# A change to a kernel

A Trainium2 kernel in raw Bass. Each change is traced through the code before it is run; then its result is given, and at the end why.

## The inputs

From the reference program:

~~~python
kernel_name = 'mk_macaron_d1_jaxref_r4_12f82f'
_drawn_inputs = setup_inputs
def setup_inputs(seed: int=0):
    np.random.seed(seed)
    _w = jnp.asarray
    def _L0_attn_setup():
        import jax, jax.numpy as jnp
        import numpy as np
        import math
        B, T, E, H = (4, 512, 256, 16)
        D = E // H
        rng = jax.random.key(seed)
        k1, k2, k3, k4, k5 = jax.random.split(rng, 5)
        scale_w = 1.0 / math.sqrt(E)
        return {'query': jax.random.normal(k1, (B, T, E), jnp.float32), 'key': jax.random.normal(k2, (B, T, E), jnp.float32), 'value': jax.random.normal(k3, (B, T, E), jnp.float32), 'in_proj_weight': jax.random.normal(k4, (3 * E, E), jnp.float32) * scale_w, 'out_proj_weight': jax.random.normal(k5, (E, E), jnp.float32) * scale_w}
    _L0_attn_in = _L0_attn_setup()
    def _L0_ffn_setup():
        import jax, jax.numpy as jnp
        import numpy as np
        E = 8
        K = 2
        D = 256
        B, N = (4, 1024)
        DC = 128
        key = jax.random.key(seed)
        ks = jax.random.split(key, 6)
        x = jax.random.normal(ks[0], (B, N, D), jnp.float32)
        cond = jax.random.normal(ks[1], (B, N, DC), jnp.float32)
        mask = jnp.ones((B, N), jnp.float32)
        W_shared = jax.random.normal(ks[2], (D, D), jnp.float32) * 0.02
        W_expert = jax.random.normal(ks[3], (D, D), jnp.float32) * 0.02
        W_gate = jax.random.normal(ks[4], (D, E - 1), jnp.float32) * 0.02
        bias = jnp.zeros((D,), jnp.float32)
        return dict(x=x, cond=cond, mask=mask, W_shared=W_shared, W_expert=W_expert, W_gate=W_gate, bias=bias)
    _L0_ffn_in = _L0_ffn_setup()
    _d = {'L0_attn_query': _L0_attn_in['query'], 'L0_attn_key': _L0_attn_in['key'], 'L0_attn_value': _L0_attn_in['value'], 'L0_attn_in_proj_weight': _L0_attn_in['in_proj_weight'], 'L0_attn_out_proj_weight': _L0_attn_in['out_proj_weight'], 'L0_ffn_cond': _L0_ffn_in['cond'], 'L0_ffn_mask': _L0_ffn_in['mask'], 'L0_ffn_W_shared': _L0_ffn_in['W_shared'], 'L0_ffn_W_expert': _L0_ffn_in['W_expert'], 'L0_ffn_W_gate': _L0_ffn_in['W_gate'], 'L0_ffn_bias': _L0_ffn_in['bias']}
    _x0 = _d['L0_attn_query']
    _d['L0_attn_query'] = jax.random.normal(jax.random.fold_in(jax.random.key(seed), 1), (8, 1024, 256), dtype=_x0.dtype)
    del _x0
    return _d
def setup_inputs(seed=0):
    import zlib
    import numpy as np
    out = dict(_drawn_inputs(seed))
    spreads = {'L0_ffn_bias': (0.0, 0.1)}
    factors = {}
    for name, (base, spread) in spreads.items():
        noise = np.random.default_rng([zlib.crc32(name.encode()), seed]).standard_normal(out[name].shape)
        drawn = base * np.exp(spread * noise) if base else spread * noise
        out[name] = jnp.asarray(drawn.astype(out[name].dtype))
    for name, factor in factors.items():
        out[name] = (out[name] * factor).astype(out[name].dtype)
    return out
~~~

## The kernel

This version passes the check below. Parts that the changes do not touch are left out, as marked.

~~~python
from contextlib import ExitStack
import concourse.bass as bass
from concourse import mybir
F32 = mybir.dt.float32
F32R = mybir.dt.float32r
BF16 = mybir.dt.bfloat16
ALU = mybir.AluOpType
ACT = mybir.ActivationFunctionType
AX = mybir.AxisListType
P = 128
B, T, E = 8, 1024, 256
H, D = 16, 16
NEXP = 7
EPS = 1e-5
CHUNK = 512
TPC = CHUNK // P
NCHUNK = B * T // CHUNK
KC = E // P
GH = 4
NG = B * H // GH
GPB = H // GH
KT = T // P
BANK = 512
YL = E + NEXP + 1
W_QK, W_V, W_SH, W_EX, W_OUT = 0, 2 * E, 3 * E, 4 * E, 4 * E + YL
WCOLS = W_OUT + E
W_FFN, W_QKV, W_PROJ = slice(W_SH, W_OUT), slice(W_QK, W_SH), slice(W_OUT, WCOLS)
HALF = P // 2
TERMS = ((0, 0), (0, 1), (1, 0))
# ... lines 30 to 55 stand in the diff
    [(7, 0, 512, 0)],
    [(6, 0, 512, 0)],
    [(5, 0, 512, 0)],
    [(4, 0, 512, 0)],
    [(2, 0, 384, 0), (0, 0, 128, 384)],
    [(6, 512, 384, 0), (4, 512, 128, 384)],
# ... lines 62 to 70 stand in the diff
    def sb(self, name, shape, dt=F32):
        return self.ctx.enter_context(self.nc.sbuf_tensor(name, shape, dt))
    def sem(self, name):
        return self.ctx.enter_context(self.nc.semaphore(name))
class Chain:
    def __init__(self, eng, sem, base):
        self.eng, self.sem, self.base, self.n = eng, sem, base, 0
    def __call__(self, ins):
        ins.then_inc(self.sem, 1)
        self.n += 1
        self.eng.wait_ge(self.sem, self.base + self.n)
class Hold:
    COLS = 8
    def __init__(self, ar):
        self.dve_out = ar.sb("hold_dve", [P, self.COLS])
        self.pool_out = ar.sb("hold_pool", [P, self.COLS])
    def dve(self, dve, col):
        dve.memset(self.dve_out[:, col:col + 1], 0.0)
    def pool(self, pool, col, zero):
        pool.tensor_tensor(self.pool_out[:, col:col + 1], zero[:, 0:1], zero[:, 1:2], ALU.add)
def project(pe, out, lh, ll, rh, rl):
    terms = [(a[ch], b[ch]) for ch in range(KC) for a, b in ((lh, rh), (lh, rl), (ll, rh))]
    for n, (a, b) in enumerate(terms):
        last = pe.matmul(out, a, b, start=(n == 0), stop=(n == len(terms) - 1))
    return last
def pairs(eng, lo, hi, step):
    if (hi - lo) % 2:
        step(lo)
        lo += 1
    with loop(eng, 0, (hi - lo) // 2) as r:
        for k in range(2):
            step(r * 2 + (lo + k))
def turns(eng, lo, hi, step):
    if (hi - lo) % 2:
        step(lo, lo % 2)
        lo += 1
    with loop(eng, 0, (hi - lo) // 2) as r:
        for k in range(2):
            step(r * 2 + (lo + k), (lo + k) % 2)
def loop(eng, lo, hi):
    return eng.bass.Fori(lo, hi, engines=(eng.engine,), hint_back_edge=True)
GATE_LINKS = 10
class Ffn:
    def __init__(self, ar, name, w, banks, zero, col=0):
        self.w, self.banks, self.hold = w, banks, ar.hold
        sb, sem = (lambda n, s, d=F32: ar.sb(f"{name}_{n}", s, d)), (lambda n: ar.sem(f"{name}_{n}"))
        self.stats = sb("stats", [P, TPC, 6])
        self.mv = sb("mv", [P, TPC, 2])
        self.veps = sb("veps", [P, TPC])
        self.nmean = sb("nmean", [P, TPC])
        self.zero, self.col = zero, col
        self.rstd = sb("rstd", [P, TPC])
        self.nbias = sb("nbias", [P, TPC])
        self.xn = sb("xn", [P, TPC, E])
        self.xh = sb("xh", [P, KC, CHUNK], F32R)
        self.xl = sb("xl", [P, KC, CHUNK], F32R)
        self.bn_done = sem("bn_done")
        self.mv_ready = sem("mv_ready")
        self.pool_chain = sem("pool_chain")
        self.xn_ready = sem("xn_ready")
        self.t_ready = sem("t_ready")
        self.xh_ready = sem("xh_ready")
        self.xl_ready = sem("xl_ready")
    def dve_stats(self, dve, k, t, x):
        dve.bn_stats(self.stats[:, t, :], x[:, t, :]).then_inc(self.bn_done, 1)
    def dve_aggregate(self, dve, k, first=False):
        dve.wait_ge(self.bn_done, k * TPC + TPC)
        if not first:
            dve.wait_ge(self.xn_ready, k * TPC)
        self.hold.dve(dve, self.col)
        for t in range(TPC):
            dve.bn_aggr(self.mv[:, t, :], self.stats[:, t, :]).then_inc(self.mv_ready, 1)
    def pool_rstd(self, pool, k, mhalf, first=False):
        ch = Chain(pool, self.pool_chain, k * 4)
        pool.wait_ge(self.mv_ready, k * TPC + TPC)
        if not first:
            pool.wait_ge(self.xn_ready, k * TPC)
        pool.tensor_tensor(self.nmean[:], self.zero[:], self.mv[:, :, 0], ALU.subtract).then_inc(self.pool_chain, 1)
        ch.n += 1
        ch(pool.tensor_scalar(self.veps[:], self.mv[:, :, 1], EPS, None, ALU.add))
        ch(pool.tensor_tensor(self.rstd[:], self.veps[:], mhalf[:], ALU.pow))
        pool.tensor_tensor(self.nbias[:], self.nmean[:], self.rstd[:], ALU.mult).then_inc(self.pool_chain, 1)
    def act_normalise(self, act, k, x, first=False, tiles=range(TPC)):
# ... lines 154 to 160 left out
    def pe_transpose(self, pe, k, ident, src=None):
        src = self.xn if src is None else src
        for ch in range(KC):
            for t in range(TPC):
                if ch == 0:
                    pe.wait_ge(self.xn_ready, k * TPC + t + 1)
                last = pe.transpose(self.banks["T"][ch][:, t * P:(t + 1) * P],
                                    src[:, t, ch * P:(ch + 1) * P], ident[:])
            last.then_inc(self.t_ready, 1)
    def act_high(self, act, k):
        for ch in range(KC):
            act.wait_ge(self.t_ready, k * KC + ch + 1)
            act.copy(self.xh[:, ch, :], self.banks["T"][ch][:]).then_inc(self.xh_ready, 1)
# ... lines 174 to 183 left out
class Experts:
    def __init__(self, ar, name, w, banks, ln, turns=1):
        self.w, self.banks, self.ln, self.turns = w, banks, ln, turns
        sb, sem = (lambda n, s, d=F32: ar.sb(f"{name}_{n}", s, d)), (lambda n: ar.sem(f"{name}_{n}"))
# ... lines 188 to 220 left out
    def act_tile(self, act, k, t, first=False, turn=0):
# ... lines 222 to 225 left out
    def dve_tile(self, dve, k, t, turn=0):
        dve.wait_ge(self.ffn_ready, k * TPC + t + 1)
        dve.wait_ge(self.xb_ready, k * TPC + t + 1)
        dve.scalar_tensor_tensor(out=self.acc[turn][:, t, :], in0=self.banks["F"][t % 2][0][:, 0:E], scalar=0.5,
                                 in1=self.xb[:, t, :], op0=ALU.mult, op1=ALU.add).then_inc(self.acc_ready, 1)
# ... lines 231 to 236 left out
    def dve_gate(self, dve, k):
# ... lines 238 to 241 left out
        for t in range(TPC):
            last = dve.max(self.top[:, t, :], self.ex[:, t, :])
            if t < TPC - 1:
                last.then_inc(self.gate_chain, 1)
                ch.n += 1
        ch(last)
        ch(dve.tensor_tensor(self.den[:], self.top[:, :, 0], self.top[:, :, 1], ALU.add))
        ch(dve.reciprocal(self.rden[:], self.den[:]))
        ch(dve.tensor_tensor(self.w2[:], self.top[:, :, 0:2], self.rden[:].unsqueeze(2).to_broadcast([P, TPC, 2]), ALU.mult))
        ch(dve.tensor_tensor(self.wsum[:], self.w2[:, :, 0], self.w2[:, :, 1], ALU.add))
        assert ch.n == GATE_LINKS
    def act_exp(self, act, k):
        act.wait_ge(self.gate_chain, k * GATE_LINKS + 2)
        act.activation(self.ex[:, :, 0:NEXP], self.dl[:], ACT.Exp, scale=2.0).then_inc(self.ex_ready, 1)
    def dve_out(self, dve, k, t, out, turn=0):
        if t == 0:
            dve.wait_ge(self.acc_ready, k * TPC + TPC)
        dve.scalar_tensor_tensor(out=out[:, t, :], in0=self.yl[turn][:, t, 0:E], scalar=self.wsum[:, t:t + 1],
                                 in1=self.acc[turn][:, t, :], op0=ALU.mult, op1=ALU.add).then_inc(self.out_ready, 1)
    def pool_xb(self, pool, k, x, hbias, first=False):
        for t in range(TPC):
            if not first:
                pool.wait_ge(self.acc_ready, k * TPC - TPC + t + 1)
            pool.tensor_tensor(self.xb[:, t, :], x[:, t, :], hbias[:], ALU.add).then_inc(self.xb_ready, 1)
# ... lines 266 to 268 left out
class Ahead:
    GROUPS = 2
    STACK = 16 * 2 * 2 * len(TERMS)
    def __init__(self, ar):
        self.qs = [ar.sb(f"qs{n}", [P, PAIRS, T], F32R) for n in range(self.GROUPS)]
        self.ks = [ar.sb(f"ks{n}", [P, PAIRS, T], F32R) for n in range(self.GROUPS)]
        self.mask = ar.sb("mask", [P, BANK])
        self.stacked = [ar.sem(f"stacked{n}") for n in range(NBUF)]
        self.ready = ar.sem("mask_ready")
    def load(self, sp, scratch, i, qs, ks, sem):
        b, gg = i // GPB, i % GPB
        for n, parts in enumerate(TERMS):
            for kind, dst in ((0, qs), (1, ks)):
                src = scratch["qk_b"][bass.ds(b, 1), kind, parts[kind], bass.ds(gg, 1)].rearrange(
                    "a o (g s) d n -> s (a o d) g n", s=2)
                for half in range(2):
                    row = half * HALF + n * D
                    sp.dma_start(dst[row:row + D, :, :].bitcast(F32), src[half]).then_inc(sem, 16)
    def pool_mask(self, pool):
        chain = Chain(pool, self.ready, 0)
        chain(pool.memset(self.mask[:], 0.0))
        diag = self.mask[:, BANK - P:BANK]
        chain(pool.affine_select(out=diag, in_=diag, compare_op=ALU.is_ge, fill=MASKED, base=0,
                                 pattern=[[-1, P]], channel_multiplier=1))
class First:
# ... lines 294 to 302 left out
    def load_num(self, sp, scratch, c):
        for ch in range(KC):
            heads = bass.ds(c // 2 * H + ch * (H // KC), H // KC)
            sp.dma_start(self.num[:, ch, :], scratch["o_rows"][heads, 0:D, bass.ds(c % 2, 1)].rearrange(
                "h d f n -> h d (f n)")).then_inc(self.o_loaded, 16)
    def load_rden(self, sp, scratch, c):
        for ch in range(KC):
            heads = bass.ds(c // 2 * H + ch * (H // KC), H // KC)
            sp.dma_start(self.rden[:, ch, :], scratch["r"][heads, bass.ds(c % 2 * CHUNK, CHUNK)].unsqueeze(1).to_broadcast(
                [H // KC, D, CHUNK])).then_inc(self.o_loaded, 16)
    def load_x1(self, sp, scratch, c):
        sp.dma_start(self.x1[:], scratch["x1"][bass.ds(c, 1)].rearrange("a p t e -> p (a t) e")).then_inc(self.x1_loaded, 16)
def stage_a(nc, psum, const, io, scratch, ahead):
    ident, mhalf, zero, hbias, wh, wl, hold = const
    with ExitStack() as ctx:
        ar = Arena(nc, ctx, hold)
        banks = {"T": psum[0:2], "F": [psum[2:4], psum[4:6]], "Q": psum[6:8]}
# ... lines 320 to 349 left out
        def _(sp):
            def load_weights(names, sem):
                for name in names:
                    src, col = io["weights"][name]
                    n = src.shape[1]
                    sp.dma_start(stage[:, :, col:col + n], src.rearrange("(k p) n -> p k n", p=P)).then_inc(sem, 16)
# ... lines 356 to 386 left out
            for g in range(ahead.GROUPS):
                c = NCHUNK - 1 - ahead.GROUPS + g
                step(c, True, c < NCHUNK - 2)
                ahead.load(sp, scratch, g, ahead.qs[g], ahead.ks[g], ahead.stacked[g])
# ... lines 391 to 421 left out
        def _(act):
            act.preload_act_table(ACT.Exp)
            def high_weights(cols):
                act.copy(wh[:, :, cols], stage[:, :, cols]).then_inc(wh_ready, 1)
# ... lines 426 to 431 left out
            def high(c, j, first):
                kind, i = PROJ[j]
                act.wait_ge(qkv_ready, c * QKV + j + 1)
                if kind == "v":
                    if not first:
                        act.wait_ge(v_stored, c * 16)
                    act.copy(v[:, 2 * i:2 * i + 2, :], proj_bank[j][:].rearrange("p (t e) -> p t e", t=2)).then_inc(qh_ready, 1)
# ... lines 439 to 525 left out
                    low(c - 1, 1)
                if nxt:
                    ln1.dve_low(dve, c + 1)
                if prev:
                    low(c - 1, 2)
                    low(c - 1, 3)
            dve.wait_ge(x_loaded, 16)
            for t in range(TPC):
                ln1.dve_stats(dve, 0, t, x)
            ln1.dve_aggregate(dve, 0, first=True)
            low_weights(W_FFN, 1)
            dve.wait_ge(brow_loaded, 16)
            dve.tensor_scalar(hbias[:], brow[:], 0.5, None, ALU.mult).then_inc(b_ready, 1)
            ln1.dve_low(dve, 0)
            step(FIRST, False, True)
            low_weights(W_QKV, 2)
            low_weights(W_PROJ, 3)
            with loop(dve, 1, NCHUNK - 1) as c:
                step(c, True, True)
            step(NCHUNK - 1, True, False)
            ln2.dve_low(dve, NCHUNK - 1)
            for i in range(NQK):
                low(NCHUNK - 1, i)
        @block.tensor
        def _(pe):
            def qkv(c, js, first=False, last=False):
                th, tl = ln2.whole()
                for j in js:
                    kind, i = PROJ[j]
                    if j == 0:
                        pe.wait_ge(ln2.xl_ready, c * KC + KC)
                        if first:
                            pe.wait_ge(wl_ready, 3)
                    if last:
                        pe.wait_ge(ql_ready, c * NQK)
                        pe.wait_ge(qh_ready, c * QKV)
                    elif j in (0, 2):
                        pe.wait_ge(ffn.yl_ready, c * TPC + TPC + 3 + j // 2)
                        pe.wait_ge(ffn.acc_ready, c * TPC + TPC + 3 + j // 2)
                    elif j == 4 and not first:
                        pe.wait_ge(ql_ready, c * NQK)
                    bank = proj_bank[j]
                    if kind == "qk":
                        cols = slice(W_QK + i * P, W_QK + (i + 1) * P)
                        project(pe, bank[:], [wh[:, ch, cols] for ch in range(KC)], [wl[:, ch, cols] for ch in range(KC)],
                                th, tl).then_inc(qkv_ready, 1)
                    else:
                        cols = slice(W_V, W_V + E)
                        for t in (2 * i, 2 * i + 1):
                            lh, ll = ln2.tile(t)
                            done = project(pe, bank[:, (t % 2) * E:(t % 2 + 1) * E], lh, ll,
                                           [wh[:, ch, cols] for ch in range(KC)], [wl[:, ch, cols] for ch in range(KC)])
                        done.then_inc(qkv_ready, 1)
            def step(c, prev, nxt, prev_first=False):
                if prev and not prev_first:
                    pe.wait_ge(ql_ready, c * NQK - 2 * NQK + 2)
                ffn.pe_tile(pe, c, 0)
                if prev and not prev_first:
                    pe.wait_ge(qh_ready, c * QKV - 2 * QKV + 4)
                ffn.pe_tile(pe, c, 1)
                ffn.pe_tile(pe, c, 2)
                if prev:
                    ln2.pe_transpose(pe, c - 1, ident)
                ffn.pe_tile(pe, c, 3)
                if prev:
                    qkv(c - 1, range(PROJ_EARLY), prev_first)
                if nxt:
                    ln1.pe_transpose(pe, c + 1, ident)
                if prev:
                    qkv(c - 1, range(PROJ_EARLY, QKV), prev_first)
            pe.wait_ge(c_ready, 5)
            ln1.pe_transpose(pe, 0, ident)
            pe.wait_ge(wl_ready, 1)
            step(FIRST, False, True)
            step(1, True, True, True)
            pairs(pe, 2, NCHUNK - 1, lambda c: step(c, True, True))
            step(NCHUNK - 1, True, False)
            ln2.pe_transpose(pe, NCHUNK - 1, ident)
            qkv(NCHUNK - 1, range(QKV), last=True)
def stage_b(nc, psum, const, scratch, ahead, chunk):
# ... lines 606 to 612 stand in the diff
        ones = ar.sb("b_ones", [2, PAIRS, T])
# ... lines 614 to 622 stand in the diff
        den = ar.sb("b_den", [EARLY, T])
        z_ready = ar.sem("b_z_ready")
        ones_ready = ar.sem("b_ones_ready")
        ones_placed = ar.sem("b_ones_placed")
        v_loaded = ar.sem("b_v_loaded")
        vx_ready = ar.sem("b_vx_ready")
        m_tile = ar.sem("b_m_tile")
        m_read = ar.sem("b_m_read")
        m_chain = ar.sem("b_m_chain")
        m_turned = ar.sem("b_m_turned")
        m_out = ar.sem("b_m_out")
        m_placed = [ar.sem(f"b_m_placed{n}") for n in range(NBUF)]
        s_tile = ar.sem("b_s_tile")
        p_ready = ar.sem("b_p_ready")
        p_masked = ar.sem("b_p_masked")
        pv_done = ar.sem("b_pv_done")
        o_out = ar.sem("b_o_out")
        o_stored = [ar.sem(f"b_o_stored{n}") for n in range(2)]
        den_loaded = ar.sem("b_den_loaded")
        r_ready = ar.sem("b_r_ready")
        r_stored = ar.sem("b_r_stored")
        ND = len(DIAG_SLOTS)
        class Group:
            def __init__(self, r, k):
                if isinstance(r, int):
                    r, k = 0, NBUF * r + k
                self.r, self.k, self.buf = r, k, k % NBUF
            def at(self, per, more=0):
                return self.r * (NBUF * per) + (self.k * per + more)
            def turn(self, per, more=0):
                return self.r * per + (self.k // NBUF * per + more)
            def next(self, n):
                return Group(self.r, self.k + n) if not isinstance(self.r, int) else Group(0, self.k + n)
# ... lines 656 to 663 stand in the diff
            return slice(h % 2 * HALF, h % 2 * HALF + n)
        def groups(eng, step):
            step(Group(0, 0), False)
            with loop(eng, 0, (NG - 2) // NBUF) as r:
                for k in range(1, NBUF + 1):
                    step(Group(r, k), False)
            step(Group(0, NG - 1), True)
        assert (NG - 2) % NBUF == 0
        block = ctx.enter_context(nc.Block())
        @block.sync
        def _(sp):
            def load(g):
                ahead.load(sp, scratch, g.at(1) % NG, qs[g.buf], ks[g.buf], stacked[g.buf])
            def load_v(g):
                i = g.at(1)
                b, gg = i // GPB, i % GPB
                sp.dma_start(vin[:], scratch["v_b"][bass.ds(b, 1), :, :, bass.ds(gg, 1)].rearrange(
                    "a k p g n -> p (a k) (g n)")).then_inc(v_loaded, 16)
            def place_ones():
                sp.wait_ge(ones_ready, 1)
                for n in range(NBUF):
                    for half in (0, HALF):
                        sp.dma_start(ks[n][half + SROWS:half + SROWS_M, :, :].bitcast(F32),
                                     ones[:]).then_inc(ones_placed, 16)
            def place_m(g):
                sp.wait_ge(m_out, g.at(1, 1))
                for n, half in enumerate((0, HALF)):
                    sp.dma_start(qs[g.buf][half + SROWS:half + SROWS_M, :, :].rearrange(
                        "r g (i p) -> r (g i) p", p=P).bitcast(F32),
                        mt[n * GH * KT:(n + 1) * GH * KT, :].bitcast(F32)).then_inc(m_placed[g.buf], 16)
            def store(g, half):
                sp.wait_ge(o_out, g.at(2, half + 1))
                sp.dma_start(scratch["o"][bass.ds(g.at(1), 1), :, half].rearrange("a r n -> (a r) n"),
                             o[:, half, :]).then_inc(o_stored[half], 16)
            load_v(Group(0, 0))
            place_ones()
            place_m(Group(0, 0))
            def step(g, last):
                if not last:
                    if not g.first:
                        sp.wait_ge(s_tile, g.at(TILES))
                    load(g.next(2))
                    sp.wait_ge(vx_ready, g.at(1, 1))
                    load_v(g.next(1))
                if last:
                    for half in range(2):
                        sp.wait_ge(o_stored[half], 16 * (NG - GPB))
                    sp.dma_start(den[:], scratch["o_rows"][0:EARLY, D].rearrange("r f n -> r (f n)")).then_inc(den_loaded, 16)
                    chunk.load_num(sp, scratch, 0)
                    chunk.load_x1(sp, scratch, 0)
                if not g.first:
                    store(g.next(-1), 1)
                if last:
                    sp.wait_ge(r_ready, 1)
                    sp.dma_start(scratch["r"][0:EARLY, :], den[:]).then_inc(r_stored, 16)
                else:
                    place_m(g.next(1))
                store(g, 0)
            groups(sp, step)
            sp.wait_ge(r_stored, 16)
            chunk.load_rden(sp, scratch, 0)
            store(Group(0, NG - 1), 1)
            for half in range(2):
                sp.wait_ge(o_stored[half], 16 * NG)
        @block.gpsimd
        def _(pool):
            filled = Chain(pool, ones_ready, 0)
            filled(pool.memset(ones[:], 1.0))
            for n in range(NBUF):
                filled(pool.memset(vx[n][:], 1.0))
            def expand_v(g):
                pool.wait_ge(v_loaded, g.at(16, 16))
                hold.pool(pool, ND, zero)
                pool.tensor_copy(vx[g.buf][:, :, :, 0:D],
                                 vin[:].rearrange("p k (h d) -> p k h d", h=GH)).then_inc(vx_ready, 1)
            def step(g, last):
                for s in DIAG_SLOTS:
# ... lines 741 to 747 stand in the diff
                    if s == LOW_DONE and not last:
                        expand_v(g.next(1))
            expand_v(Group(0, 0))
            groups(pool, step)
        @block.scalar
        def _(act):
            def out_m(g):
                act.wait_ge(m_turned, g.at(1, 1))
# ... lines 756 to 783 stand in the diff
        @block.vector
        def _(dve):
            dve.memset(mparts[:].bitcast(F32), 0.0).then_inc(z_ready, 1)
# ... lines 787 to 802 stand in the diff
                ins.then_inc(m_read, 1)
            def part(g, n):
                if n == 0:
                    dve.wait_ge(m_read, g.at(TILES, TILES))
                    two = slice(KT // 2, KT)
                    dve.tensor_tensor(pm[:, g.buf, 0, :, two], pm[:, g.buf, 0, :, two], pm[:, g.buf, 1, :, two],
                                      ALU.max).then_inc(m_chain, 1)
                    return
                if n == 1 and not g.first:
                    dve.wait_ge(m_turned, g.at(1))
                dve.wait_ge(m_chain, g.at(3, n))
                whole = pm[:, g.buf, 0, :, :].rearrange("p (s g) i -> p s (g i)", s=2)
                if n == 1:
                    ins = dve.tensor_scalar(mparts[:, 0:2, 0, :], whole, -1.0, None, ALU.mult)
                else:
                    ins = dve.scalar_tensor_tensor(out=mparts[:, 0:2, 1, :], in0=whole, scalar=-1.0,
                                                   in1=mparts[:, 0:2, 0, :].bitcast(F32), op0=ALU.mult, op1=ALU.subtract)
                ins.then_inc(m_chain, 1)
            def next_maxima(g):
                for a in range(AHEAD):
                    for h in range(GH):
                        if a == 0 and h < 3:
                            part(g, h)
                        maximum(g.next(1), a, h)
            def step(g, last):
                if last:
                    dve.wait_ge(den_loaded, 16)
                    dve.reciprocal(den[:], den[:]).then_inc(r_ready, 1)
                    dve.wait_ge(chunk.o_loaded, chunk.LOADS)
                    for ch in range(KC):
                        dve.tensor_tensor(chunk.on[:, ch, :], chunk.num[:, ch, :], chunk.rden[:, ch, :],
                                          ALU.mult).then_inc(chunk.on_ready, 1)
                    return
                for a in range(AHEAD, NSLOT):
                    for h in range(GH):
                        maximum(g.next(1), a, h)
                next_maxima(g.next(1))
            for a in range(NSLOT):
                for h in range(GH):
                    maximum(Group(0, 0), a, h)
            next_maxima(Group(0, 0))
            groups(dve, step)
        @block.tensor
# ... lines 846 to 864 stand in the diff
                t, h = s * GH + n, S_ORDER[n]
                if t == 0:
# ... lines 867 to 881 stand in the diff
                pe.wait_ge(p_ready, g.at(TILES, GH * (s + 1)))
                if DIAG[s]:
# ... lines 884 to 915 stand in the diff
            for a in range(AHEAD):
                for h in range(GH):
                    max_tile(Group(0, 1), a, h)
                if a == 0:
                    turn_m(Group(0, 0))
            groups(pe, step)
            for s in (NSLOT - 2, NSLOT - 1):
                values(Group(0, NG - 1), s)
def stage_c(nc, psum, const, io, scratch, chunk):
    ident, mhalf, zero, hbias, wh, wl, hold = const
    with ExitStack() as ctx:
        ar = Arena(nc, ctx, hold)
        banks = {"T": psum[0:2], "F": [psum[2:4], psum[4:6]]}
        o_bank = psum[6:8]
        num, rden, on, x1, LOADS = chunk.num, chunk.rden, chunk.on, chunk.x1, chunk.LOADS
        o_loaded, x1_loaded, on_ready = chunk.o_loaded, chunk.x1_loaded, chunk.on_ready
        oh = ar.sb("c_oh", [P, KC, CHUNK], F32R)
        ol = ar.sb("c_ol", [P, KC, CHUNK], F32R)
        den = ar.sb("c_den", [P, T * H // P])
        x2 = ar.sb("c_x2", [P, TPC, E])
        out = ar.sb("c_out", [P, TPC, E])
        ln = Ffn(ar, "c_ln", (wh, wl), banks, zero)
        ffn = Experts(ar, "c_ffn", (wh, wl), banks, ln, turns=2)
        den_loaded = ar.sem("c_den_loaded")
        r_ready = ar.sem("c_r_ready")
        r_stored = ar.sem("c_r_stored")
        oh_ready = ar.sem("c_oh_ready")
        ol_ready = ar.sem("c_ol_ready")
        op_ready = ar.sem("c_op_ready")
        x2_ready = ar.sem("c_x2_ready")
        stored = ar.sem("c_stored")
        c_ready = ar.sem("c_c_ready")
        block = ctx.enter_context(nc.Block())
        @block.sync
        def _(sp):
            def load_o(c):
                chunk.load_num(sp, scratch, c)
                chunk.load_rden(sp, scratch, c)
            def store(c):
                sp.wait_ge(ffn.out_ready, c * TPC + TPC)
                sp.dma_start(io["out"][bass.ds(c, 1)].rearrange("a p t e -> p (a t) e"), out[:]).then_inc(stored, 16)
            def step(c, prev2, nxt, nxt2):
                if nxt:
                    sp.wait_ge(x2_ready, c * TPC + TPC)
                    chunk.load_x1(sp, scratch, c + 1)
                if nxt2:
                    sp.wait_ge(on_ready, c * KC + 2 * KC)
                    load_o(c + 2)
                if prev2:
                    store(c - 2)
            sp.dma_start(den[:], scratch["o_rows"][EARLY:B * H, D].rearrange("h f (q n) -> h (f q) n", n=T * H // P)).then_inc(den_loaded, 16)
            sp.wait_ge(on_ready, KC)
            load_o(1)
            step(0, False, True, True)
            sp.wait_ge(r_ready, 1)
            sp.dma_start(scratch["r"][EARLY:B * H, :].rearrange("h (q n) -> (h q) n", n=T * H // P), den[:]).then_inc(r_stored, 16)
            sp.wait_ge(r_stored, 16)
            step(1, False, True, True)
            with loop(sp, 2, NCHUNK - 2) as c:
                step(c, True, True, True)
            step(NCHUNK - 2, True, True, False)
            step(NCHUNK - 1, True, False, False)
            store(NCHUNK - 2)
            store(NCHUNK - 1)
            sp.wait_ge(stored, NCHUNK * 16)
        @block.gpsimd
        def _(pool):
            pool.memset(ffn.ex[:], 0.0).then_inc(c_ready, 1)
            def divide(c):
                pool.wait_ge(o_loaded, c * LOADS + LOADS)
                pool.wait_ge(ol_ready, c * KC)
                for ch in range(KC):
                    pool.tensor_tensor(on[:, ch, :], num[:, ch, :], rden[:, ch, :], ALU.mult).then_inc(on_ready, 1)
            def low(c):
                for ch in range(KC):
                    pool.wait_ge(oh_ready, c * KC + ch + 1)
                    pool.tensor_tensor(ol[:, ch, :], on[:, ch, :], oh[:, ch, :].bitcast(F32),
                                       ALU.subtract).then_inc(ol_ready, 1)
            def step(c, nxt, first=False):
                if nxt:
# ... lines 996 to 1004 left out
        def _(act):
            act.wait_ge(c_ready, 1)
            def high(c, first=False):
                if not first:
                    act.wait_ge(op_ready, c * TPC)
                for ch in range(KC):
                    act.wait_ge(on_ready, c * KC + ch + 1)
                    act.copy(oh[:, ch, :], on[:, ch, :]).then_inc(oh_ready, 1)
            def step(c, parity, prev2, prev, here, nxt):
                turn = 1 - parity
                k = FIRST if isinstance(c, int) and c == 1 else c - 1
                fresh = isinstance(c, int) and c < 3
# ... lines 1017 to 1043 left out
        def _(dve):
            def output(c, t, turn):
                if t == 0:
                    if not (isinstance(c, int) and c == 0):
                        dve.wait_ge(stored, c * 16)
                ffn.dve_out(dve, c, t, out, turn)
            def residual(c, tiles, later=True):
                for t in tiles:
# ... lines 1052 to 1057 left out
                    dve.tensor_tensor(x2[:, t, :], o_bank[t % 2][:, (t // 2) * E:(t // 2 + 1) * E], x1[:, t, :],
                                      ALU.add).then_inc(x2_ready, 1)
# ... lines 1060 to 1063 left out
            def step(c, parity, prev2, prev, here):
                turn = 1 - parity
                def collect(t):
                    if not (isinstance(c, int) and c < 3):
# ... lines 1068 to 1103 left out
        def _(pe):
            def project_out(c, later, tiles):
# ... lines 1106 to 1110 left out
                for t in tiles:
# ... lines 1112 to 1114 left out
                    project(pe, o_bank[t % 2][:, (t // 2) * E:(t // 2 + 1) * E],
# ... lines 1116 to 1133 left out
def macaron(nc, x, wqkv_t, wsh_t, wex_t, wgate, wout_t, bias, out):
# ... lines 1135 to 1137 left out
    scr_o = nc.dram_tensor("scr_o", [NG, P, 2, CHUNK], F32).ap()
    scr_r = nc.dram_tensor("scr_r", [B * H, T], F32).ap()
    scratch = {
        "qk": scr_qk,
        "qk_b": scr_qk.rearrange("b k q (g h d) f n -> b k q g h d (f n)", g=GPB, h=GH),
# ... lines 1143 to 1146 left out
        "o_rows": scr_o.rearrange("g (h r) f n -> (g h) r f n", h=GH),
# ... lines 1148 to 1156 left out
    with ExitStack() as ctx:
        ar = Arena(nc, ctx)
        psum = [ctx.enter_context(nc.psum_tensor(f"bank{n}", [P, BANK], F32)) for n in range(8)]
# ... lines 1160 to 1167 left out
        with ExitStack() as both:
            ahead = Ahead(Arena(nc, both))
            stage_a(nc, psum, const, io, scratch, ahead)
            stage_b(nc, psum, const, scratch, ahead, chunk)
        stage_c(nc, psum, const, io, scratch, chunk)
# ... lines 1173 to 1193 left out
~~~

## The check

Each version is built for the chip and then run in the instruction-level simulator with its race detector on. The run must end, and the outputs must be finite and agree with the reference within bounds. A version can fail by a data race, a semaphore race, a deadlock, NaN or inf, wrong values, a read of memory that it has not written, or a refusal by the build. The simulator fills memory that was never written with NaN and refuses most reads of bytes that still belong to an earlier tile.

## Change 1, to the kernel above

~~~diff
--- before.py
+++ after.py
@@ -30,26 +30,30 @@
 SROWS = len(TERMS) * D
 SROWS_M = SROWS + 2
 PAIRS = GH // 2
-S_ORDER, M_ORDER = (0, 2, 1, 3), (1, 3, 0, 2)
+S_ORDER, M_ORDER = (1, 3, 0, 2), (0, 2, 1, 3)
 NBUF = 3
 AHEAD = 3
 MASKED = -1.0e38
 SLOTS = [
     [(0, 0, 512, 0)],
+    [(1, 128, 384, 0), (3, 384, 128, 384)],
+    [(2, 256, 256, 0), (6, 768, 256, 256)],
     [(0, 512, 512, 0)],
-    [(1, 128, 384, 0), (7, 896, 128, 384)],
-    [(2, 256, 256, 0), (6, 768, 256, 256)],
-    [(3, 384, 128, 0), (5, 640, 384, 128)],
     [(1, 512, 512, 0)],
     [(2, 512, 512, 0)],
     [(3, 512, 512, 0)],
     [(4, 512, 512, 0)],
+    [(5, 640, 384, 0), (7, 896, 128, 384)],
 ]
 NSLOT = len(SLOTS)
 TILES = NSLOT * GH
 DIAG = [[off for j, q0, n, off in s if q0 == j * P] for s in SLOTS]
 DIAG_SLOTS = [s for s in range(NSLOT) if DIAG[s]]
-LOW_DONE, HIGH_DONE = 4, 8
+LOW_DONE, HIGH_DONE = 2, 8
+VALUE_PIECES = [[(s, *piece) for piece in SLOTS[s] if (s > LOW_DONE) == (piece[1] >= BANK)] for s in range(NSLOT)]
+VALUE_PIECES[LOW_DONE + 1] += [(LOW_DONE, *piece) for piece in SLOTS[LOW_DONE] if piece[1] >= BANK]
+PROB_BUF = [s % 3 for s in range(NSLOT)]
+PROB_BUF[LOW_DONE] = 3
 MAX_SLOTS = [
     [(3, 0, 512, 0)],
     [(7, 512, 512, 0)],
@@ -62,9 +66,9 @@
     [(1, 0, 256, 0), (5, 512, 256, 256)],
 ]
 EARLY = (B - 1) * H
-SB = 3
-M_BANK = 2
-TURN_NEXT = SB * (GH // SB) + M_BANK
+SB, MB = 3, 4
+TURN_SLOT = NSLOT - AHEAD
+TURN_TILE = TURN_SLOT * GH + GH - 1
 class Arena:
     def __init__(self, nc, ctx, hold=None):
         self.nc, self.ctx, self.hold = nc, ctx, hold
@@ -606,7 +610,7 @@
     ident, _, zero, *_, hold = const
     with ExitStack() as ctx:
         ar = Arena(nc, ctx, hold)
-        s_bank, m_bank, o_bank = psum[0:SB], psum[SB:2 * SB], psum[2 * SB:2 * SB + 2]
+        s_bank, m_bank, o_bank = psum[0:SB], psum[SB:SB + MB], psum[SB + MB]
         more = range(ahead.GROUPS, NBUF)
         qs = ahead.qs + [ar.sb(f"b_qs{n}", [P, PAIRS, T], F32R) for n in more]
         ks = ahead.ks + [ar.sb(f"b_ks{n}", [P, PAIRS, T], F32R) for n in more]
@@ -614,9 +618,9 @@
         mask, stacked, STACK = ahead.mask, ahead.stacked, ahead.STACK
         vx = [ar.sb(f"b_vx{n}", [P, KT, GH, 2 * D]) for n in range(NBUF)]
         vin = ar.sb("b_vin", [P, KT, GH * D])
-        probs = ar.sb("b_probs", [P, NBUF, GH, BANK])
+        probs = ar.sb("b_probs", [P, max(PROB_BUF) + 1, GH, BANK])
         o = ar.sb("b_o", [P, 2, BANK])
-        junk = ar.sb("b_junk", [P, SB, BANK], BF16)
+        junk = ar.sb("b_junk", [P, MB, BANK], BF16)
         pm = ar.sb("b_pm", [P, NBUF, 2, GH, KT])
         mparts = ar.sb("b_mparts", [P, P // (GH * KT), 2, PAIRS * KT], F32R)
         mt = ar.sb("b_mt", [2 * GH * KT, P], F32R)
@@ -656,8 +660,15 @@
             @property
             def first(self):
                 return isinstance(self.r, int) and self.k == 0
-        def score_bank(t, last):
-            return (s_bank + m_bank)[t % (2 * SB)] if last else s_bank[t % SB]
+        def ring(g, t):
+            return g.k * (TILES + 1) + t + (t >= TURN_TILE)
+        def score_bank(g, t, last):
+            if last:
+                n = t % (SB + MB)
+                return m_bank[n - SB] if n >= SB else s_bank[ring(g, n) % SB]
+            return s_bank[ring(g, t) % SB]
+        def turn_bank(g):
+            return s_bank[(ring(g, TURN_TILE) - 1) % SB]
         def place(h):
             return h % 2 * PAIRS + h // 2
         def rows(h, n):
@@ -741,7 +752,7 @@
                     pool.wait_ge(p_ready, g.at(TILES, GH * (s + 1)))
                     hold.pool(pool, DIAG_SLOTS.index(s), zero)
                     for n, off in enumerate(DIAG[s]):
-                        blk = probs[:, s % NBUF, :, off:off + P]
+                        blk = probs[:, PROB_BUF[s], :, off:off + P]
                         ins = pool.affine_select(out=blk, in_=blk, compare_op=ALU.is_ge, fill=0.0, base=0,
                                                  pattern=[[0, GH], [1, P]], channel_multiplier=-1)
                     ins.then_inc(p_masked, 1)
@@ -756,28 +767,30 @@
                 if not g.first:
                     p = g.next(-1)
                     act.wait_ge(m_placed[p.buf], p.turn(32, 32))
-                act.copy(mt[:], m_bank[M_BANK][0:2 * GH * KT, 0:P]).then_inc(m_out, 1)
+                bank = turn_bank(g.next(-1)) if g.k or not isinstance(g.r, int) else s_bank[SB - 1]
+                act.copy(mt[:], bank[0:2 * GH * KT, 0:P]).then_inc(m_out, 1)
             def out_o(g, half):
                 act.wait_ge(pv_done, g.at(NSLOT, (LOW_DONE, HIGH_DONE)[half] + 1))
                 if not g.first:
                     act.wait_ge(o_stored[half], g.at(16))
-                act.copy(o[:, half, :], o_bank[half][:]).then_inc(o_out, 1)
+                act.copy(o[:, half, :], o_bank[:]).then_inc(o_out, 1)
             def exp(g, s, last):
                 if not (g.first and s < NBUF):
                     act.wait_ge(pv_done, g.at(NSLOT, s - NBUF + 1))
                 for n, h in enumerate(S_ORDER):
+                    if n == GH - 1:
+                        if s == 1 and not g.first:
+                            out_o(g.next(-1), 1)
+                        if s == LOW_DONE + 2:
+                            out_o(g, 0)
+                        if s == TURN_SLOT and not last:
+                            out_m(g.next(1))
                     t = s * GH + n
                     act.wait_ge(s_tile, g.at(TILES, t + 1))
-                    act.activation(probs[:, s % NBUF, h, :], score_bank(t, last)[:], ACT.Exp).then_inc(p_ready, 1)
+                    act.activation(probs[:, PROB_BUF[s], h, :], score_bank(g, t, last)[:], ACT.Exp).then_inc(p_ready, 1)
             def step(g, last):
                 for s in range(NSLOT):
                     exp(g, s, last)
-                    if s == 2 and not g.first:
-                        out_o(g.next(-1), 1)
-                    if s == NSLOT - AHEAD and not last:
-                        out_m(g.next(1))
-                    if s == LOW_DONE + 3:
-                        out_o(g, 0)
             out_m(Group(0, 0))
             groups(act, step)
             out_o(Group(0, NG - 1), 1)
@@ -787,16 +800,16 @@
             dve.wait_ge(z_ready, 1)
             def maximum(g, a, n):
                 t, h = a * GH + n, M_ORDER[n]
-                bank = m_bank[t % SB]
+                bank = m_bank[t % MB]
                 pieces = [(i, bank[:, off:off + w], w, off, k0 + w == (i + 1) * P) for i, k0, w, off in MAX_SLOTS[a]]
                 dve.wait_ge(m_tile, g.at(TILES, t + 1))
                 if any(diagonal for *_, diagonal in pieces):
-                    if not (g.first and t < SB):
-                        dve.wait_ge(m_read, g.at(TILES, t - SB + 1))
+                    if not (g.first and t < MB):
+                        dve.wait_ge(m_read, g.at(TILES, t - MB + 1))
                     hold.dve(dve, t % 4)
                 for i, src, w, off, diagonal in pieces:
                     if diagonal:
-                        ins = dve.tensor_tensor_reduce(junk[:, t % SB, off:off + w], src, mask[:, BANK - w:BANK], 1.0, 0.0, ALU.add,
+                        ins = dve.tensor_tensor_reduce(junk[:, t % MB, off:off + w], src, mask[:, BANK - w:BANK], 1.0, 0.0, ALU.add,
                                                        ALU.max, pm[:, g.buf, 0, place(h), i:i + 1])
                     else:
                         ins = dve.tensor_reduce(pm[:, g.buf, 1, place(h), i:i + 1], src, AX.X, ALU.max)
@@ -846,19 +859,22 @@
         def _(pe):
             def turn_m(g):
                 pe.wait_ge(m_chain, g.at(3, 3))
-                pe.wait_ge(m_read, g.at(TILES, TILES + M_BANK + 1))
-                pe.transpose(m_bank[M_BANK][:, 0:P],
+                if g.k or not isinstance(g.r, int):
+                    p = g.next(-1)
+                    pe.wait_ge(p_ready, p.at(TILES, TURN_TILE - SB + 1))
+                    bank = turn_bank(p)
+                else:
+                    bank = s_bank[SB - 1]
+                pe.transpose(bank[:, 0:P],
                              mparts[:].rearrange("p q r n -> p (q r n)").bitcast(F32), ident[:]).then_inc(m_turned, 1)
             def max_tile(g, a, n):
                 t, h = a * GH + n, M_ORDER[n]
                 if t == 0:
                     pe.wait_ge(stacked[g.buf], g.turn(STACK, STACK))
-                if not (g.first and t < SB):
-                    pe.wait_ge(m_read, g.at(TILES, t - SB + 1))
-                if t == TURN_NEXT and not g.first:
-                    pe.wait_ge(m_out, g.at(1))
+                if not (g.first and t < MB):
+                    pe.wait_ge(m_read, g.at(TILES, t - MB + 1))
                 for i, k0, w, off in MAX_SLOTS[a]:
-                    last = pe.matmul(m_bank[t % SB][:, off:off + w], qs[g.buf][rows(h, SROWS), h // 2, i * P:(i + 1) * P],
+                    last = pe.matmul(m_bank[t % MB][:, off:off + w], qs[g.buf][rows(h, SROWS), h // 2, i * P:(i + 1) * P],
                                      ks[g.buf][rows(h, SROWS), h // 2, k0:k0 + w], start=True, stop=True)
                 last.then_inc(m_tile, 1)
             def score_tile(g, s, n, last):
@@ -867,15 +883,20 @@
                     if g.first:
                         pe.wait_ge(ones_placed, 16 * 2 * NBUF)
                     pe.wait_ge(m_placed[g.buf], g.turn(32, 32))
-                if last and t == SB:
-                    pe.wait_ge(m_read, NG * TILES + AHEAD * GH)
-                elif last and t > SB:
-                    if t >= 2 * SB:
-                        pe.wait_ge(p_ready, g.at(TILES, t - 2 * SB + 1))
+                if last and t >= SB:
+                    if t == SB:
+                        pe.wait_ge(m_read, NG * TILES)
+                    if t >= SB + MB:
+                        pe.wait_ge(p_ready, g.at(TILES, t - SB - MB + 1))
+                elif not last and TURN_TILE <= t < TURN_TILE + SB:
+                    if t == TURN_TILE + SB - 1:
+                        pe.wait_ge(m_out, g.at(1, 2))
+                    else:
+                        pe.wait_ge(p_ready, g.at(TILES, t - SB + 2))
                 elif not (g.first and t < SB):
                     pe.wait_ge(p_ready, g.at(TILES, t - SB + 1))
                 for j, q0, w, off in SLOTS[s]:
-                    done = pe.matmul(score_bank(t, last)[:, off:off + w], ks[g.buf][rows(h, SROWS_M), h // 2, j * P:(j + 1) * P],
+                    done = pe.matmul(score_bank(g, t, last)[:, off:off + w], ks[g.buf][rows(h, SROWS_M), h // 2, j * P:(j + 1) * P],
                                      qs[g.buf][rows(h, SROWS_M), h // 2, q0:q0 + w], start=True, stop=True)
                 done.then_inc(s_tile, 1)
             def values(g, s):
@@ -884,32 +905,44 @@
                     pe.wait_ge(p_masked, g.at(ND, DIAG_SLOTS.index(s) + 1))
                 if s == 0:
                     pe.wait_ge(vx_ready, g.at(1, 1))
-                if s < 2 and not g.first:
-                    pe.wait_ge(o_out, g.at(2, s - 1))
-                for j, q0, n, off in SLOTS[s]:
-                    half, col = q0 // BANK, q0 % BANK
+                    if not g.first:
+                        pe.wait_ge(o_out, g.at(2))
+                if s == LOW_DONE + 1:
+                    pe.wait_ge(o_out, g.at(2, 1))
+                pieces = VALUE_PIECES[s]
+                for n, (src, j, q0, w, off) in enumerate(pieces):
+                    col = q0 % BANK
                     for h in range(GH):
-                        last = pe.matmul(o_bank[half][2 * D * h:2 * D * (h + 1), col:col + n], vx[g.buf][:, j, h, :],
-                                         probs[:, s % NBUF, h, off:off + n], start=(j == 0),
-                                         stop=(s in (LOW_DONE, HIGH_DONE) and half == (s == HIGH_DONE)),
+                        last = pe.matmul(o_bank[2 * D * h:2 * D * (h + 1), col:col + w], vx[g.buf][:, j, h, :],
+                                         probs[:, PROB_BUF[src], h, off:off + w], start=(j == 0),
+                                         stop=(s in (LOW_DONE, HIGH_DONE) and n == len(pieces) - 1),
                                          tile_position=(0, 2 * D * h))
                 last.then_inc(pv_done, 1)
+            def event(g, s):
+                if s >= 2:
+                    values(g, s - 2)
+                elif not g.first:
+                    values(g.next(-1), NSLOT - 2 + s)
             def step(g, last):
+                def maxima(s, n):
+                    if not last:
+                        a = s + AHEAD
+                        if a < NSLOT:
+                            max_tile(g.next(1), a, n)
+                        else:
+                            max_tile(g.next(2), a - NSLOT, n)
                 for s in range(NSLOT):
-                    for h in range(GH):
-                        score_tile(g, s, h, last)
-                        if s == NSLOT - AHEAD + 1 and h == 0 and not last:
-                            turn_m(g.next(1))
-                        if not last:
-                            a = s + AHEAD
-                            if a < NSLOT:
-                                max_tile(g.next(1), a, h)
-                            else:
-                                max_tile(g.next(2), a - NSLOT, h)
-                    if s >= 2:
-                        values(g, s - 2)
-                    elif not g.first:
-                        values(g.next(-1), NSLOT - 2 + s)
+                    score_tile(g, s, 0, last)
+                    maxima(s, 0)
+                    score_tile(g, s, 1, last)
+                    maxima(s, 1)
+                    maxima(s, 2)
+                    score_tile(g, s, 2, last)
+                    event(g, s)
+                    if s == TURN_SLOT and not last:
+                        turn_m(g.next(1))
+                    maxima(s, 3)
+                    score_tile(g, s, 3, last)
             for a in range(NSLOT):
                 for h in range(GH):
                     max_tile(Group(0, 0), a, h)
~~~

### Trace

1. Hunks in order.
 - `S_ORDER`/`M_ORDER` are swapped, `SLOTS` is reordered, and `LOW_DONE` goes from 4 to 2. `VALUE_PIECES` and `PROB_BUF` are new.
 - `SB, MB = 3, 4`; `TURN_SLOT` = 9-3 = 6 and `TURN_TILE` = 27 replace `M_BANK` and `TURN_NEXT`.
 - PSUM becomes 3 score banks, 4 max banks and one `o_bank`. `probs` has 4 buffers and `junk` has 4.
 - `ring`, `score_bank(g, t, last)` and `turn_bank` place the score tiles and the turn.
 - Pool masks through `PROB_BUF[s]`.
 - ACT: `out_m` reads the turn bank, and `out_o` and `out_m` move in front of the fourth exp of slots 1, 4 and 6.
 - DVE: `maximum` goes modulo MB.
 - PE: turn waits, max waits, score waits (the last group's among them), values from `VALUE_PIECES`, and a new order within `step`.

2. Slot tables. Pieces with q0 == j*P sit in slots 0, 1, 2, 7 and 8, so `ND` is 5 and `hold.pool` uses columns 0..5 of 8. Slots 0, 1 and 2 give low pieces. `VALUE_PIECES[3]` is (3,0,512,512,0) followed by (2,6,768,256,256). j=0 comes first in each half, so `start=(j == 0)` clears the bits before the other pieces add. Each head owns its own 32-partition quadrant. Low has j=0,1,3,2; high has j=0,6,1,2,3,4,5,7. Every key block is covered once.

3. Can a prob buffer be overwritten early? `PROB_BUF` = [0,1,3,0,1,2,0,1,2]. Exp of slot s waits for values(s-3). Slot 3 reuses buffer 0 after values(0), slot 6 after values(3), and slot 5 reuses buffer 2 from the earlier group's slot 8. Buffer 3 is read by values(2) and values(3), and rewritten at the next group's slot 2, which waits for values(8) of this group. The slot 2 mask is awaited in values(2), ahead of values(3) on the PE queue. No early overwrite.

4. The single `o_bank`. values(g,0) waits `o_out` >= 2g, the high copy of g-1. values(g,3) waits >= 2g+1, the low copy of g. ACT's low copy waits `pv_done` >= 9g+3, and the high copy waits for 9g+9. The two uses alternate with an order in both directions.

5. Could those copies deadlock? ACT stops before t=7 for values(g-1,8), which PE issues in slot 1 after score tile 6. ACT stops before t=19 for values(g,2), issued after tile 18, which needs only `p_ready` of tile 15. values(g,3) comes in slot 5, where tiles 20, 21 and 22 need exps 17, 18 and 19, and the copy does not depend on them. SP: `store(g-1,1)` waits `o_out` >= 2g, `place_m(g+1)` waits `m_out` >= g+2, then `store(g,0)` follows. ACT's next `out_o(g,1)` needs only store(g-1,1). No cycle.

6. Score ring. Position is 37k + t, plus one from t=27; 3*37 is a multiple of 3, so the static k in the loop is consistent with r. The turn takes position 37k+27, formerly tile 24's bank, and waits `p_ready` 25, which is right. Tile 27 (position 28) replaces tile 25 and waits 26. Tile 28 waits 27. Tile 29 replaces the turn and waits `m_out` >= g+2, raised by `out_m(g+1)`. Tile 30 replaces tile 27 and waits 28. Next group's tile 0 replaces tile 33 and waits 36g+34. Group 0's turn in `s_bank[2]` precedes tile 0's `m_placed` wait, itself behind `m_out`. Every slot of the ring is guarded.

7. Turn progress. `turn_m(g+1)` needs part(g+1,2) on DVE, which sits behind maximum(g+2,0,0) and (0,1). PE issues those as `maxima(6,0)` and `maxima(6,1)` before the turn. part(g+1,0) needs all of g+1's tiles, issued by slot 5. ACT has done exps 24..26 before `out_m`. It advances.

8. Max ring. 36 is a multiple of 4, so t % 4 stays aligned across groups; writer and reader both use `t - MB + 1`. `junk` follows the same index. Fine in steady state.

9. The last group. `score_bank` puts t=3 in `m_bank[0]`, t=4 in `m_bank[1]`, t=5 and t=6 in `m_bank[2]` and `m_bank[3]`. Who used those banks last? `groups` runs 0, then 1..30 in the loop, then 31. Step 30 is not last, so its slots 6, 7 and 8 call `max_tile(g.next(2), ...)`, group 32, tiles 0..11. DVE's step 30 calls `next_maxima(g.next(1))`, whose `maximum(g.next(1), a, h)` reads those same 12 tiles. `m_read` therefore ends at 32*36 + 12 = 1164. Tiles 8..11 of group 32 are the last contents of `m_bank[0..3]`, and their reads raise `m_read` to 1161..1164.

10. Which wait protects them? The removed line was `pe.wait_ge(m_read, NG * TILES + AHEAD * GH)`, 1164. The new one is `pe.wait_ge(m_read, NG * TILES)`, 1152, at t == 3 only. PE had already waited for more: tile 11 of group 32 waited 1152 + 11 - 4 + 1 = 1160. So the new wait adds nothing, and DVE's reads of tiles 8..11 remain uncovered.

11. Is there an indirect order? Tile 0 of group 31 waits `m_placed`, which follows `m_out`, `m_turned` and `m_chain` of group 31; DVE's last link, part(31,2), precedes maximum(32,0,2) and so tile 8. Tiles 0..2 wait `p_ready` from ACT, which hears DVE only through PE, by that turn and by `s_tile`, so it tells PE nothing new. values(30,7), issued in slot 0, waits `p_ready` and `p_masked`; Pool hears from ACT, not directly from DVE's maxima. `vx_ready` and `o_out` carry nothing later from DVE. Tiles 4, 5 and 6 add no wait, being under SB + MB = 7. DVE's last step, with `r_ready`, gives nothing that PE awaits before t=3. Nothing orders DVE's reads of tiles 8..11 before PE's score matmuls at t=3..6.

12. Consequence on the chip: the Trainium skill's PSUM page says that a TensorE write and a VectorE access on one bank and quadrant at once is a collision, and asks for a semaphore guard by bank. The maxima of group 32 are thrown away, so the values could still be right, yet the accesses stay unordered.

13. Remaining places. Last-group tiles t >= 7 wait `p_ready` t-6, the former user of the same bank, correct. Expand_v is at slot 2, a diagonal slot; `vx` of g+1 belonged to g-2, finished by then. `probs` grows 8 KiB and `junk` 1 KiB per partition; the full total cannot be formed from the printed lines.

14. Weighing: the new slot, ring and output-bank logic closes. The handover of max banks to the last group's scores lacks 12 counts, four of them not covered otherwise. A detector that judges by semaphore order should report DVE's read of `m_bank[0]` against PE's write at t=3. Should it judge only by simulated time, DVE might be ahead and the version would get through. The forecast is a data race in PSUM.

Verdict before the run: it fails with a data race (chance of passing: 12 in 100).

### Result

The version failed with a data race.

~~~text
PsumBankConflict: PSUM bank conflict (core 0): PE WRITE(bank3) and the earlier DVE READ(bank3) both use PSUM bank 3, partitions 0-31, and nothing orders them: the earlier instruction is DVE instruction #4046 and engine PE is only synchronized with DVE instructions through #4045.
Prior Instruction I-6061 : DVE TensorReduce wait:S[b_m_tile]>=R[DVE_tmp_6058] out=[dt.float32@b_pm_set+167:[[192, 128], [1, 1]]] in=[dt.float32@bank3_set:[[512, 128], [1, 512]]] op=AluOpType.max axis=AxisListType.X  update:S[b_m_read]++1
Current Instruction I-8268 :  PE Matmult wait:S[b_m_read]>=1152 out=[dt.float32@bank3_set:[[512, 128], [1, 512]]] in=[dt.float32r@qs1_set+1024:[[2048, 50], [1, 512]], dt.float32r@ks1_set+1024:[[2048, 50], [1, 128]]] start_tensor_calc=True stop_tensor_calc=True tile_size=(64, 128) tile_position=(0, 0)  update:S[b_s_tile]++1
~~~

## Trying a fix

Steps 9 and 10 found this fault. The message's PE Matmult on bank3, released by `b_m_read` >= 1152, is the last group's score tile at `t == SB` in `m_bank[0]`; the unordered DVE TensorReduce is #4046, while PE knows DVE only through #4045. The wait must count group 32's twelve reads too, which gives 1164.

~~~diff
--- before.py
+++ after.py
@@ -886,5 +886,5 @@
                 if last and t >= SB:
                     if t == SB:
-                        pe.wait_ge(m_read, NG * TILES)
+                        pe.wait_ge(m_read, NG * TILES + AHEAD * GH)
                     if t >= SB + MB:
                         pe.wait_ge(p_ready, g.at(TILES, t - SB - MB + 1))
~~~

At 1164 all reads of tiles 8 to 11 of group 32 are done before tiles 3 to 6 of group 31 take the four max banks. The wait cannot hang: PE issues those twelve maxima in step 30, and DVE's part(31, 1) needs only turn 30, done earlier. No space or other count changes. The ring, turn, output and prob-buffer waits recount correctly, so the remaining risk is a hidden second fault, likely small. Chance of passing: 90 in 100.

The patched version passed the check.

The run confirms that the handover at `t == SB` was the failing place and that nothing behind it trips the check; it was not run on a chip. The patch cures the fault. Score tile 3 by itself needs only count 1161; the rest of the count covers tiles 4 to 6. One claim of the forecast is too narrow: `part(31, 1)` "needs only turn 30", yet it also waits for `m_chain` at 94, raised by `part(31, 0)`.

## Why change 1 failed

The rule that decides the case is on the Trainium skill's PSUM page: a TensorE write and a VectorE read of one bank and quadrant at once raise `PSUM_COLLISION`, so banks need semaphore guards. Before the change, the wait for `NG * TILES + AHEAD * GH` at the first borrowed bank protected these score matmuls. A chip is exposed to the error whenever the two accesses overlap, though these maxima are discarded.

The trace in hindsight. The forecast before the run was right, with the right cause. Steps 9 and 10 decided it: they followed the lookahead past the last group and compared its final count with what PE had waited for. One slip, in step 5: "ACT's next `out_o(g,1)` needs only store(g-1,1)"; the code also waits for `pv_done` at 9g+9, as step 4 had said. Step 14's doubt whether the detector goes by simulated time was a guess, and the message settles it: "nothing orders them". The pass of the patched version supports the deadlock, ring and prob-buffer closures under the simulator only.

To carry over. When a final iteration borrows banks from another ring, compute the semaphore count of that ring's very last reader, including lookahead work issued past the last group, and compare it with what the borrower waits for, itself or through an earlier wait.
